# A change to a kernel

A Trainium2 kernel in raw Bass. Each change is traced through the code before it is run; then its result is given, and at the end why.

## The inputs

The reference program's inputs, by name, type and shape:

~~~text
x: float32 [4096, 128]
adj: float32 [4096, 4096]
L0_gnn_kernel: float32 [128, 128]
L0_gnn_bias: float32 [128]
L0_gnn_beta: float32 [4096]
L0_ffn_Wr: float32 [128, 64]
L0_ffn_br: float32 [64]
L0_ffn_W1: float32 [64, 128, 256]
L0_ffn_b1: float32 [64, 256]
L0_ffn_W2: float32 [64, 256, 128]
L0_ffn_b2: float32 [64, 128]
~~~

## The kernel

This version passes the check below. Parts that the changes do not touch are left out, as marked.

~~~python
from contextlib import ExitStack
import numpy as np
import concourse.bass as bass
from concourse import mybir
ALU = mybir.AluOpType
ACT = mybir.ActivationFunctionType
AX_X = mybir.AxisListType.X
F32 = mybir.dt.float32
F32R = mybir.dt.float32r
BF16 = mybir.dt.bfloat16
I32 = mybir.dt.int32
U32 = mybir.dt.uint32
P = 128
N = 4096
D = 128
H = 256
E = 64
K = 2
EPS = 1e-5
HC = H // P
TILES = N // P
GT = 4
NT = 2 * GT
GN = GT * P
TILES_OF = (4, 4, 4, 4, 4, 4, 4, 2, 1, 1)
GROUPS = len(TILES_OF)
FIRST_TILE = tuple(sum(TILES_OF[:g]) for g in range(GROUPS))
FULL = TILES_OF.index(2)
CJ = 4
CHUNKS = TILES // CJ
ROW = D + 4
ANSWER = D
PAD_DMAS = 8
PAD_RUN = 8
PAD_BLOCKS = P // PAD_RUN // PAD_DMAS
PADS = ((0, 0, 1, 0, 1, 0, 0, 1), (0, 1, 0, 1, 1, 1, 1, 0))
EXPERT_ROWS = N
NO_ANSWER = 1 << 20
SKIP = 1 << 21
B1_COL = H + HC * D
B2_COL = B1_COL + HC
WCOLS = B2_COL + 1
QUAD = 4
SLOTS = 8
SP_SLOTS = 4
BUFS, DEEP = 2, 4
LIST_BANK = 3
EARLY = 2 * SLOTS
REST_CAP = N * K // P + E
OCTETS = (EARLY + REST_CAP) // SLOTS
FIRST_SPLITS = (5, 6)
SPLITS = tuple((g, k) for g in range(GROUPS)
               for k in (FIRST_SPLITS if g == 0 else range(7) if g < FULL else range(3) if g == FULL else ()))
PARTS = 3
RING = 5
BATCHES = ((4, 4), (8, 4), (12, 8), (20, 8), (28, 4), (0, 4))
X_BEFORE = (1, 3, 4, 6)
OUT_CH = 4
OUT_STEPS = TILES // OUT_CH
def batch_of(j):
    return next(b for b, (first, count) in enumerate(BATCHES) if first <= j < first + count)
def half_made(b):
    return sum(count // 2 for _, count in BATCHES[:b])
def dve_half(b):
    first, count = BATCHES[b]
    return range(first, first + count // 2)
def act_half(b):
    first, count = BATCHES[b]
    return range(first + count // 2, first + count)
def z_made(j):
    b = batch_of(j)
    if j in dve_half(b):
        return "dve", half_made(b) + j - dve_half(b)[0] + 1
    return "act", half_made(b) + j - act_half(b)[0] + 1
def chunks_of(g):
    return CHUNKS * TILES_OF[g] // GT
def tiles_in_chunk(g):
    return TILES // chunks_of(g)
def chunk_order(g):
    own = FIRST_TILE[g] // tiles_in_chunk(g)
    return [k for k in range(chunks_of(g)) if k != own] + [own]
def chunk_no(g, k):
    return CHUNKS // GT * FIRST_TILE[g] + k
def group_and_chunk(n):
    g = next(g for g in range(GROUPS) if n < chunk_no(g, chunks_of(g)))
    return g, n - chunk_no(g, 0)
def is_split(g, k):
    return (g, k) in SPLITS
def split_no(g, k):
    return SPLITS.index((g, k))
def chunk_of_split(m):
    return chunk_no(*SPLITS[m])
def slot_of(g, k):
    return (chunk_no(g, k) + 1) % RING
def landed(g, k):
    return 16 * (chunk_no(g, k) // RING + 1)
def buffer_of(g):
    return FIRST_TILE[g] // GT % 2
def tiles_of(g):
    start = FIRST_TILE[g] % GT
    return range(start, start + TILES_OF[g])
def span_of(g):
    return slice(tiles_of(g)[0], tiles_of(g)[-1] + 1)
def columns_of(g):
    return slice(tiles_of(g)[0] * P, (tiles_of(g)[-1] + 1) * P)
def all_scattered(g):
    return sum(TILES_OF[h] for h in range(g + 1) if buffer_of(h) == buffer_of(g)) * K * 16
def lone_wait(eng, semaphore, value, passed):
    eng.wait_ge(semaphore, value)
    eng.sem_inc(passed, 1)
class Steps:
    def __init__(self, eng, sem):
        self.eng, self.sem, self.n = eng, sem, 0
    def after(self, instruction):
        instruction.then_inc(self.sem, 1)
        self.n += 1
        self.eng.wait_ge(self.sem, self.n)
def program(nc, x, adj_t, gnn_w, gnn_b, beta, wr, br, w_pack, out):
    rows = nc.dram_tensor("dispatched_rows", [E * EXPERT_ROWS, ROW], F32).ap()
    y_tok = nc.dram_tensor("expert_answers", [N * K, D], F32).ap()
    with ExitStack() as ctx:
        def sb(name, shape, dt=F32):
            return ctx.enter_context(nc.sbuf_tensor(name, shape, dt))
        def sem(name):
            return ctx.enter_context(nc.semaphore(name))
        def psum(name, cols):
            return ctx.enter_context(nc.psum_tensor(name, [P, cols], F32))
# ... lines 128 to 138 left out
        xt_ps = [rank_bank, spare_bank]
        up_ps = agg_ps
        down_ps = [pair[:, 0:512], pair[:, 512:1024], turn_ps[:], logit_bank[:]]
        last_ps = logit_bank
# ... lines 143 to 157 left out
        before = sb("before", [P, P], BF16)
# ... lines 159 to 208 left out
        table = sb("table", [2, P], I32)
        early_table = sb("early_table", [1, EARLY], I32)
        capped = sb("capped", [P, E])
        handled = sb("handled", [P, E])
# ... lines 213 to 218 left out
        def in_ring(cols, pattern, **sizes):
            nonlocal taken
            taken += cols
            assert taken <= RING * CJ * GN
            return ring[:, taken - cols:taken].rearrange(pattern, **sizes)
        w_sb = in_ring(SLOTS * WCOLS, "p (s c) -> p s c", s=SLOTS)
        xin = in_ring(SLOTS * ROW, "p (s c) -> p s c", s=SLOTS)
        xt_sb = sb("xt_sb", [P, 2, P])
        h_sb = in_ring(DEEP * HC * P, "p (b c t) -> p b c t", b=DEEP, c=HC)
        y_sb = in_ring(SLOTS * D, "p (s f) -> p s f", s=SLOTS)
        ans = sb("ans", [P, SLOTS], I32)
# ... lines 230 to 281 left out
        tile_in = [sem(f"tile_in{s}") for s in range(SLOTS)]
        x_turned = sem("x_turned")
        xt_ready = sem("xt_ready")
        up_done = sem("up_done")
        h_ready = sem("h_ready")
        down_done = sem("down_done")
        y_ready = sem("y_ready")
        y_out = [sem(f"y_out{s}") for s in range(SLOTS)]
        y_back = [sem(f"y_back{c}") for c in range(OUT_STEPS)]
        gates_done = sem("gates_done")
# ... lines 292 to 294 left out
        def quads_in_use(eng):
            return eng.value_load(table[1:2, 0:1], min_val=REST_CAP // 2 // QUAD, max_val=(EARLY + REST_CAP) // QUAD)
        def load_starts(engine, starts, first, tiles):
            return nc.values_load_multi_w_load_instructions(
                starts[0:1, bass.ds(first, tiles)], engines=[engine], min_val=0, max_val=E * EXPERT_ROWS - P)[1]
        def wait_full_scattered(eng):
            eng.wait_ge(scattered[buffer_of(FULL - 1)], all_scattered(FULL - 1))
            eng.wait_ge(scattered[buffer_of(FULL - 2)], all_scattered(FULL - 2))
        def wait_all_scattered(eng):
            eng.wait_ge(scattered[buffer_of(FULL - 1)], all_scattered(FULL - 1))
            eng.wait_ge(scattered[buffer_of(GROUPS - 1)], all_scattered(GROUPS - 1))
        def load_weights(eng, start, s):
            eng.dma_start(w_sb[:, s], w_pack[bass.ds(start // EXPERT_ROWS, 1)].rearrange("a p c -> (a p) c")).then_inc(tile_in[s], 16)
        def load_rows(eng, start, s):
            eng.dma_start(xin[:, s], rows[bass.ds(start, P), :]).then_inc(tile_in[s], 16)
        def load_tile(eng, start, s):
            load_weights(eng, start, s)
            load_rows(eng, start, s)
        def ahead(eng, turn, half, quads, steps):
            start, end = half * QUAD, half * QUAD + QUAD
            alike = end - max(distance for distance, _ in steps)
            def run(tiles, with_next):
                for s in tiles:
                    for distance, step in steps:
                        n = s + distance
                        if n < end or with_next:
                            if n < SLOTS:
                                step(turn, n)
                            else:
                                step(turn + 1, n - SLOTS)
            run(range(start, alike), False)
            with eng.If(turn * 2 + (half + 1) < quads):
                run(range(alike, end), True)
            with eng.If(turn * 2 + (half + 1) >= quads):
                run(range(alike, end), False)
        def ahead_once(turn, s, steps):
            for distance, step in steps:
                n = s + distance
                step(turn + n // SLOTS, n % SLOTS)
        def down_bank(turn, s):
            if isinstance(turn, int) and turn == 0 and s == LIST_BANK:
                return 0
            return s % DEEP
        SP, ACTIVATION = mybir.EngineType.SP, mybir.EngineType.Activation
        def group(g):
            return slice(FIRST_TILE[g], FIRST_TILE[g] + TILES_OF[g])
        block = ctx.enter_context(nc.Block())
        @block.sync
        def _(sp):
            x_tiles = x.rearrange("(p t) f -> p t f", p=P)
            def load_x(b):
                first, count = BATCHES[b]
                sp.dma_start(x_sb[:, first:first + count], x_tiles[:, first:first + count]).then_inc(x_in[b], 16)
            load_x(0)
            def load_chunk(g, k):
                before_n = chunk_no(g, k) - RING
                if before_n >= 0:
                    before_g, before_k = group_and_chunk(before_n)
                    if is_split(before_g, before_k):
                        sp.wait_ge(lo_ready, split_no(before_g, before_k) + 1)
                    else:
                        sp.wait_ge(chunk_used, before_n + 1)
                s = slot_of(g, k)
                sp.dma_start(adj_sb[:, s], adj_t[chunk_no(g, chunk_order(g)[k])]).then_inc(adj_in[s], 16)
            for k in range(CHUNKS):
                load_chunk(0, k)
                if k < len(X_BEFORE) - 1:
                    for b in range(X_BEFORE[k], X_BEFORE[k + 1]):
                        load_x(b)
                if k == 1:
                    sp.wait_ge(bias_zero, 1)
                    sp.dma_start(gnn_w_sb[:], gnn_w).then_inc(params_in, 16)
                    sp.dma_start(beta_sb[:], beta).then_inc(params_in, 16)
                    sp.dma_start(gnn_b_sb[P - 1:P, :], gnn_b.partition_broadcast(1)).then_inc(params_in, 16)
                    sp.dma_start(wr_sb[:], wr).then_inc(params_in, 16)
                    sp.dma_start(br_sb[:], br.partition_broadcast(P)).then_inc(params_in, 16)
            sp.wait_ge(consts, 1)
            blocks = rows.rearrange("(e s r) c -> e s (r c)", e=E, r=PAD_RUN)
            padded = 0
            for g in range(1, GROUPS):
                for k in range(chunks_of(g)):
                    load_chunk(g, k)
                    for _ in range(PADS[g - 1][k] if g <= len(PADS) else 0):
                        start = padded // PAD_BLOCKS % 2 * E
                        sp.dma_start(blocks[:, padded:padded + PAD_BLOCKS],
                                     pad_rows[start:start + E, None, :].to_broadcast([E, PAD_BLOCKS, PAD_RUN * ROW])).then_inc(prefilled, 16)
                        padded += PAD_BLOCKS
            assert padded == P // PAD_RUN
            def next_tile(start, turn, s):
                sp.wait_ge(down_done, turn * SLOTS + (s + 1 + DEEP))
                load_tile(sp, start, s)
            sp.wait_ge(early_table_ready, 1)
            starts = load_starts(SP, early_table, 0, SLOTS)
            sp.wait_ge(chunk_used, chunk_no(GROUPS - 1, 0))
            for s in range(SLOTS):
                load_weights(sp, starts[s], s)
            wait_full_scattered(sp)
            for s in range(SLOTS):
                load_rows(sp, starts[s], s)
            starts = load_starts(SP, early_table, SLOTS, SP_SLOTS)
            for s in range(SP_SLOTS):
                next_tile(starts[s], 0, s)
            sp.wait_ge(table_ready, 1)
            quads = quads_in_use(sp)
            wait_all_scattered(sp)
            with sp.Fori(1, OCTETS - 1) as turn:
                with sp.If(turn * 2 + 2 < quads):
                    starts = load_starts(SP, table, turn * SLOTS + (SLOTS - EARLY), SP_SLOTS)
                    for s in range(QUAD):
                        next_tile(starts[s], turn, s)
                    with sp.If(turn * 2 + 3 < quads):
                        for s in range(QUAD, SP_SLOTS):
                            next_tile(starts[s], turn, s)
            for s in range(SLOTS):
                sp.wait_ge(y_out[s], ((quads + (1 if s < QUAD else 0)) // 2) * 16)
            answers = y_tok.rearrange("(p t k) f -> p t k f", p=P, k=K)
            for c in range(OUT_STEPS):
                sp.dma_start(y_in[:, c * OUT_CH:(c + 1) * OUT_CH], answers[:, c * OUT_CH:(c + 1) * OUT_CH]).then_inc(y_back[c], 16)
            for c in range(OUT_STEPS):
                sp.wait_ge(o_ready, c + 1)
                sp.dma_start(out.rearrange("(p t) f -> p t f", p=P)[:, c * OUT_CH:(c + 1) * OUT_CH],
                             x_sb[:, c * OUT_CH:(c + 1) * OUT_CH]).then_inc(stored, 16)
            sp.wait_ge(stored, 16 * OUT_STEPS)
        @block.gpsimd
        def _(pool):
            own = Steps(pool, pool_own)
            pool.memset(eps_sb[:], EPS).then_inc(eps_ready, 1)
            pool.memset(ones_b[:], 1.0).then_inc(ones_ready, 1)
            pool.memset(z_sb[:, :, D - 1:D], 1.0).then_inc(z_ones, 1)
            pool.memset(gnn_b_sb[:], 0.0).then_inc(bias_zero, 1)
            pool.memset(ident[:], 0.0)
            pool.memset(last_row[:], 0.0)
            pool.memset(before[:], 0.0)
            pool.memset(ones_f[:], 1.0)
            pool.memset(seen[:], 0.0)
            own.after(pool.memset(payload[:, :, :, :, ANSWER + 1:ROW], 0.0))
            pool.affine_select(out=ident[:], in_=ident[:], compare_op=ALU.not_equal, fill=1.0, base=0,
                               pattern=[[-1, P]], channel_multiplier=1)
            pool.affine_select(out=last_row[:], in_=last_row[:], compare_op=ALU.not_equal, fill=1.0, base=1 - P,
                               pattern=[[0, P]], channel_multiplier=1)
            pool.affine_select(out=before[:], in_=before[:], compare_op=ALU.is_ge, fill=1.0, base=0,
                               pattern=[[-1, P]], channel_multiplier=1)
            pool.iota(iota_e[:], [[1, E]], base=0, channel_multiplier=0, allow_small_or_imprecise_dtypes=True)
            pool.iota(iota_back[:], [[0, 1]], base=-P, channel_multiplier=1, allow_small_or_imprecise_dtypes=True)
            pool.iota(iota_part[:], [[0, 1]], base=0, channel_multiplier=1, allow_small_or_imprecise_dtypes=True)
            pool.iota(answer_tab[:], [[K, TILES], [1, K]], base=0, channel_multiplier=TILES * K,
                      allow_small_or_imprecise_dtypes=True)
            own.after(pool.memset(pad_rows[:], 0.0))
            pool.memset(pad_rows[:].rearrange("p (r c) -> p r c", r=PAD_RUN)[:, :, ANSWER:ANSWER + 1], float(NO_ANSWER))
            own.after(pool.tensor_copy(gnn_wd[:, D:D + 1], last_row[:, 0:1]))
            pool.sem_inc(consts, 1)
            def low_z(b):
                first, count = BATCHES[b]
                pool.wait_ge(z_hi_ready, b + 1)
                for t in range(first, first + count, GT):
                    quad = slice(t, t + GT)
                    pool.tensor_tensor(z_lo[:, quad, :], z_sb[:, quad, :], z_hi[:, quad, :].bitcast(F32),
                                       ALU.subtract).then_inc(z_lo_ready, 1)
            for b in range(len(BATCHES)):
                low_z(b)
            def dispatch(g):
                b, span = buffer_of(g), span_of(g)
                if g <= FULL:
                    if g >= 2:
                        pool.wait_ge(scattered[b], all_scattered(g - 2))
                    whole = slice(g * GT, g * GT + GT)
                    own.after(pool.tensor_copy(payload[:, b, :, :, ANSWER], answer_tab[:, whole, :]))
                pool.wait_ge(mask_ready, g + 1)
                if TILES_OF[g] == GT:
                    own.after(pool.tensor_tensor(more[:], mask[:, b, 0:2, :], mask[:, b, 2:4, :], ALU.add))
                    own.after(pool.tensor_tensor(more[:, 0, :], more[:, 0, :], more[:, 1, :], ALU.add))
                elif TILES_OF[g] == 2:
                    own.after(pool.tensor_tensor(more[:, 0, :], mask[:, b, span.start, :], mask[:, b, span.start + 1, :], ALU.add))
                pool.wait_ge(rank_done, g + 1)
                if g == FULL:
                    pool.wait_ge(early_total_done, 1)
                added = more[:, 0, :] if TILES_OF[g] > 1 else mask[:, b, span.start, :]
                pool.tensor_tensor(seen[:], seen[:], added, ALU.add).then_inc(seen_ready, 1)
                pool.wait_ge(prefilled, 16 * PAD_DMAS)
# ... lines 474 to 481 left out
            def scatter_answers(turn, s):
                lone_wait(pool, y_ready, turn * SLOTS + (s + 1 + DEEP), passed)
                pool.indirect_dma_start(y_tok, bass.IndirectOffsetOnAxis(ap=ans[:, s:s + 1], axis=0),
                                        y_sb[:, s, :], None, bounds_check=N * K - 1,
                                        oob_is_err=False).then_inc(y_out[s], 16)
            for s in range(SLOTS):
                scatter_answers(0, s)
            pool.wait_ge(table_ready, 1)
            quads = quads_in_use(pool)
            with pool.Fori(1, OCTETS) as turn:
                for half in range(2):
                    with pool.If(turn * 2 + half < quads):
                        for s in range(half * QUAD, half * QUAD + QUAD):
                            scatter_answers(turn, s)
        @block.scalar
        def _(act):
# ... lines 498 to 500 left out
            def root_z(b):
                first, count = BATCHES[b]
                act.wait_ge(var0, b + 1)
                nc.scalar.activation(root0[:, first:first + count], mv0[:, first:first + count, 1], ACT.Sqrt,
                                     bias=eps_sb[:]).then_inc(std0, 1)
            def make_z(b):
                act.wait_ge(shift0, b + 1)
                for t in act_half(b):
                    nc.scalar.activation(z_sb[:, t, 0:D - 1], x_sb[:, t, 0:D - 1], ACT.Identity,
                                         bias=shift0_sb[:, t:t + 1], scale=rstd0[:, t:t + 1]).then_inc(z_by_act, 1)
            def high_z(b):
                first, count = BATCHES[b]
                act.wait_ge(z_by_act, half_made(b + 1))
                act.wait_ge(z_by_dve, half_made(b + 1))
                nc.scalar.copy(z_hi[:, first:first + count, :], z_sb[:, first:first + count, :]).then_inc(z_hi_ready, 1)
            root_z(0)
            for b in range(len(BATCHES)):
                make_z(b)
                if b + 1 < len(BATCHES):
                    root_z(b + 1)
                high_z(b)
            def round_chunk(g, k):
                if not is_split(g, k):
                    return
                act.wait_ge(adj_in[slot_of(g, k)], landed(g, k))
                m = split_no(g, k)
                if m >= PARTS:
                    act.wait_ge(chunk_used, chunk_of_split(m - PARTS) + 1)
                nc.scalar.copy(high[:, m % PARTS], adj_sb[:, slot_of(g, k)]).then_inc(hi_ready, 1)
            def copy_agg(g):
                act.wait_ge(chunk_used, chunk_no(g, chunks_of(g)))
                nc.scalar.copy(agg_sb[:, columns_of(g)], agg_ps[g % 2][:, 0:TILES_OF[g] * P]).then_inc(agg_copied, 1)
            def root(g):
                act.wait_ge(var1, g + 1)
                nc.scalar.activation(std[:, span_of(g)], mv[:, span_of(g), 1], ACT.Sqrt, bias=eps_sb[:]).then_inc(std1, 1)
            def normalise(g):
                act.wait_ge(shift_ready, g + 1)
                if 2 <= g <= FULL:
                    act.wait_ge(scattered[buffer_of(g)], all_scattered(g - 2))
                for n, t in enumerate(tiles_of(g), FIRST_TILE[g]):
                    last = nc.scalar.activation(payload[:, buffer_of(g), t, :, 0:D],
                                                x_sb[:, n:n + 1, :].to_broadcast([P, K, D]), ACT.Identity,
                                                bias=shift[:, t:t + 1], scale=rstd[:, t:t + 1])
                last.then_inc(z1_ready, 1)
            def copy_z1t(g):
                act.wait_ge(z1_turned, g + 1)
                nc.scalar.copy(z1t[:, columns_of(g)], turn_ps[:, columns_of(g)]).then_inc(z1t_ready, 1)
            for k in FIRST_SPLITS:
                round_chunk(0, k)
            for k in range(PARTS):
                round_chunk(1, k)
            for g in range(1, FULL + 1):
                copy_agg(g - 1)
                round_chunk(g, 3)
                root(g - 1)
                round_chunk(g, 4)
                normalise(g - 1)
                round_chunk(g, 5)
                copy_z1t(g - 1)
                round_chunk(g, 6)
                for k in range(PARTS):
                    if g < FULL:
                        round_chunk(g + 1, k)
            for g in range(FULL, GROUPS):
                if g == GROUPS - 2:
                    act.wait_ge(early_list_turned, 1)
                    nc.scalar.copy(early_table[:], early_ps[0:1, E:E + EARLY]).then_inc(early_table_ready, 1)
                copy_agg(g)
                root(g)
                normalise(g)
                copy_z1t(g)
            act.wait_ge(early_table_ready, 1)
            act.wait_ge(diff_ready, 1)
            nc.scalar.activation(ex[:], diff[:], ACT.Exp).then_inc(ex_ready, 1)
            act.sem_inc(y_ready, DEEP)
            def copy_y(turn, s):
                act.wait_ge(down_done, turn * SLOTS + (s + 1 + DEEP))
                nc.scalar.copy(y_sb[:, s, :], down_ps[down_bank(turn, s)][:, 0:D]).then_inc(y_ready, 1)
            starts = load_starts(ACTIVATION, early_table, SLOTS + SP_SLOTS, SLOTS - SP_SLOTS)
            for s in range(SLOTS):
                copy_y(0, s)
                if s >= SP_SLOTS:
                    load_tile(act, starts[s - SP_SLOTS], s)
            act.wait_ge(table_ready, 1)
            quads = quads_in_use(act)
            wait_all_scattered(act)
            def copy_octet(turn):
                for half in range(2):
                    with act.If(turn * 2 + half < quads):
                        for s in range(half * QUAD, half * QUAD + QUAD):
                            copy_y(turn, s)
            with act.Fori(1, OCTETS - 1) as turn:
                with act.If(turn * 2 + 3 < quads):
                    starts = load_starts(ACTIVATION, table, turn * SLOTS + (SLOTS + SP_SLOTS - EARLY), SLOTS - SP_SLOTS)
                    for s in range(SLOTS):
                        copy_y(turn, s)
                        if s >= SP_SLOTS:
                            load_tile(act, starts[s - SP_SLOTS], s)
                with act.If(turn * 2 + 3 >= quads):
                    copy_octet(turn)
            copy_octet(OCTETS - 1)
            act.wait_ge(gates_done, 1)
            for c in range(OUT_STEPS):
                act.wait_ge(y_back[c], 16)
                for t in range(c * OUT_CH, (c + 1) * OUT_CH):
                    last = nc.scalar.activation(y_in[:, t, 1, :], y_in[:, t, 1, :], ACT.Identity, scale=gates[:, t, 1:2])
                last.then_inc(scaled, 1)
        @block.vector
        def _(dve):
            own = Steps(dve, dve_own)
            v = nc.vector
            def spread_x(b):
                first, count = BATCHES[b]
                dve.wait_ge(x_in[b], 16)
                for t in range(count):
                    last = v.bn_stats(stats0[:, b % 2, t, :], x_sb[:, first + t, :])
                own.after(last)
                for t in range(count):
                    last = v.bn_aggr(mv0[:, first + t, :], stats0[:, b % 2, t, :])
                last.then_inc(var0, 1)
            def make_z(b):
                first, count = BATCHES[b]
                tiles = slice(first, first + count)
                dve.wait_ge(std0, b + 1)
                own.after(v.reciprocal(rstd0[:, tiles], root0[:, tiles]))
                v.scalar_tensor_tensor(out=shift0_sb[:, tiles], in0=mv0[:, tiles, 0], scalar=-1.0, in1=rstd0[:, tiles],
                                       op0=ALU.mult, op1=ALU.mult).then_inc(shift0, 1)
                for t in dve_half(b):
                    v.tensor_scalar(z_sb[:, t, 0:D - 1], x_sb[:, t, 0:D - 1], mv0[:, t, 0:1], rstd0[:, t:t + 1],
                                    ALU.subtract, ALU.mult).then_inc(z_by_dve, 1)
            spread_x(0)
            for b in range(len(BATCHES)):
                if b + 1 < len(BATCHES):
                    spread_x(b + 1)
                make_z(b)
            def low_part(g, k):
                if not is_split(g, k):
                    return
                m = split_no(g, k)
                dve.wait_ge(hi_ready, m + 1)
                v.tensor_tensor(low[:, m % PARTS], adj_sb[:, slot_of(g, k)], high[:, m % PARTS].bitcast(F32),
                                ALU.subtract).then_inc(lo_ready, 1)
            def residual(g):
                dve.wait_ge(gnn_done, g + 1)
                if TILES_OF[g] == GT:
                    own.after(v.reciprocal(scale[:], gnn_ps[:, :, :, D]))
                else:
                    half, some = tiles_of(g)[0] // 2, slice(tiles_of(g)[0] % 2, tiles_of(g)[-1] % 2 + 1)
                    own.after(v.reciprocal(scale[:, half, some], gnn_ps[:, half, some, D]))
                for n, t in enumerate(tiles_of(g), FIRST_TILE[g]):
                    last = v.scalar_tensor_tensor(out=x_sb[:, n, :], in0=gnn_ps[:, t // 2, t % 2, 0:D],
                                                  scalar=scale[:, t // 2, t % 2:t % 2 + 1], in1=x_sb[:, n, :],
                                                  op0=ALU.mult, op1=ALU.add)
                own.after(last)
                for n, t in enumerate(tiles_of(g), FIRST_TILE[g]):
                    last = v.bn_stats(stats[:, t, :], x_sb[:, n, :])
                own.after(last)
                for t in tiles_of(g):
                    last = v.bn_aggr(mv[:, t, :], stats[:, t, :])
                last.then_inc(var1, 1)
            def shifts(g):
                dve.wait_ge(std1, g + 1)
                span = span_of(g)
                own.after(v.reciprocal(rstd[:, span], std[:, span]))
                v.scalar_tensor_tensor(out=shift[:, span], in0=mv[:, span, 0], scalar=-1.0, in1=rstd[:, span],
                                       op0=ALU.mult, op1=ALU.mult).then_inc(shift_ready, 1)
            def add_diag(g):
                k = chunks_of(g) - 1
                dve.wait_ge(adj_in[slot_of(g, k)], landed(g, k))
                chunk = adj_sb[:, slot_of(g, k), :].rearrange("p (u n) -> p u n", u=tiles_in_chunk(g))
                for t in range(TILES_OF[g]):
                    own_rows = chunk[:, (FIRST_TILE[g] + t) % tiles_in_chunk(g), t * P:(t + 1) * P]
                    n = FIRST_TILE[g] + t
                    v.scalar_tensor_tensor(out=own_rows, in0=ident[:], scalar=beta_sb[:, n:n + 1], in1=own_rows,
                                           op0=ALU.mult, op1=ALU.add).then_inc(diag_added, 1)
# ... lines 676 to 690 left out
            def place(g):
                dve.wait_ge(rank_done, g + 1)
                span = span_of(g)
                for k in range(K):
                    last = v.tensor_tensor(work[:, span, k, :], hot[:, span, k, :], rank_ps[:, span], ALU.mult)
                own.after(last)
                own.after(v.tensor_reduce(rank[:, span], work[:, span], AX_X, ALU.add))
                v.scalar_tensor_tensor(out=slot[:, buffer_of(g), span], in0=top_i[:, span, 0:K], scalar=float(EXPERT_ROWS),
                                       in1=rank[:, span], op0=ALU.mult, op1=ALU.add).then_inc(slots_ready, 1)
# ... lines 700 to 737 left out
                choose(g - 1)
                if g < FULL:
                    low_part(g + 1, 0)
                place(g - 1)
                if g < FULL:
                    low_part(g + 1, 1)
                    low_part(g + 1, 2)
            residual(FULL)
            shifts(FULL)
            add_diag(FULL + 1)
            list_early()
            choose(FULL)
            for g in range(FULL + 1, GROUPS):
                residual(g)
                if g + 1 < GROUPS:
                    add_diag(g + 1)
                    place(g - 1)
                    shifts(g)
                else:
                    shifts(g)
                    place(g - 1)
                choose(g)
            place(GROUPS - 1)
            v.tensor_tensor(diff[:], top[:, :, 1], top[:, :, 0], ALU.subtract).then_inc(diff_ready, 1)
            def list_counts():
                dve.wait_ge(total_done, 1)
                v.tensor_scalar(spare[:], last_ps[:, 0:E], float(-P), 0.0, ALU.add, ALU.max)
                own.after(v.tensor_scalar(cnt_i[:], last_ps[:, 0:E], float(P - 1), None, ALU.add))
                own.after(v.tensor_scalar(tiles_i[:], cnt_i[:], 7, None, ALU.logical_shift_right))
                own.after(v.tensor_copy(tiles_f[:], tiles_i[:]))
                own.after(v.tensor_tensor(tiles_f[:], tiles_f[:], handled[:], ALU.subtract))
            total = upto[:, E - 1:E]
            def list_totals():
                own.after(v.tensor_tensor_scan(upto[:], tiles_f[:], ones_f[:, 0:E], 0.0, ALU.add, ALU.mult))
                v.tensor_scalar(past[:], upto[:], iota_part[:], None, ALU.is_le)
                v.scalar_tensor_tensor(out=lw[:], in0=upto[:], scalar=iota_part[:], in1=upto[:], op0=ALU.is_le, op1=ALU.mult)
                v.tensor_tensor(in_use, iota_part[:], total, ALU.is_lt)
                own.after(v.tensor_scalar(q_i[:, 0:1], total, float(EARLY + QUAD - 1), None, ALU.add))
                v.tensor_scalar(q_i[:, 1:2], q_i[:, 0:1], 2, None, ALU.logical_shift_right)
                own.after(v.tensor_reduce(expert, past[:], AX_X, ALU.add))
            def list_experts():
                v.tensor_reduce(first, lw[:], AX_X, ALU.max)
                v.scalar_tensor_tensor(out=own_handled[:], in0=iota_e[:], scalar=expert, in1=handled[:], op0=ALU.is_equal, op1=ALU.mult)
                own.after(v.scalar_tensor_tensor(out=own_spare[:], in0=iota_e[:], scalar=expert, in1=spare[:], op0=ALU.is_equal, op1=ALU.mult))
                v.tensor_reduce(latest, own_spare[:], AX_X, ALU.add)
                own.after(v.tensor_reduce(held, own_handled[:], AX_X, ALU.add))
            def list_starts():
                own.after(v.tensor_tensor(base, first, held, ALU.subtract))
                own.after(v.tensor_scalar(wanted, iota_part[:], base, float(P), ALU.subtract, ALU.mult))
                own.after(v.tensor_tensor(taken_row, wanted, latest, ALU.min))
                own.after(v.scalar_tensor_tensor(out=start_row, in0=expert, scalar=float(EXPERT_ROWS), in1=taken_row,
                                                 op0=ALU.mult, op1=ALU.add))
                v.tensor_tensor(lst[:, 0:1], start_row, in_use, ALU.mult)
                v.tensor_copy(lst[:, 1:2], q_i[:, 1:2])
                own.after(v.tensor_tensor(again, wanted, taken_row, ALU.subtract))
                own.after(v.tensor_scalar(again, again, float(-P), in_use, ALU.add, ALU.mult))
                own.after(v.tensor_scalar(again_diag[:], ident[:], again, None, ALU.mult))
                dve.sem_inc(list_ready, 1)
            def list_to_tables():
                dve.wait_ge(list_turned, 1)
                v.tensor_copy(table[:], last_ps[0:2, 0:P]).then_inc(table_ready, 1)
                v.tensor_scalar(skip_tab[:, EARLY:EARLY + P], last_ps[:, P:2 * P], iota_back[:], float(SKIP), ALU.is_gt, ALU.mult).then_inc(skip_ready, 1)
            def make_gates():
                dve.wait_ge(ex_ready, 1)
                own.after(v.tensor_scalar(den[:], ex[:], 1.0, None, ALU.add))
                own.after(v.reciprocal(den[:], den[:]))
                v.tensor_copy(gates[:, :, 0], den[:])
                own.after(v.tensor_tensor(gates[:, :, 1], ex[:], den[:], ALU.mult))
                dve.sem_inc(gates_done, 1)
            dve.sem_inc(xt_ready, BUFS)
            dve.sem_inc(h_ready, BUFS)
            def copy_xt(turn, s):
                dve.wait_ge(x_turned, turn * SLOTS + (s + 1 + BUFS))
                dve.wait_ge(up_done, turn * SLOTS + (s + 1))
                v.tensor_copy(xt_sb[:, s % 2, :], xt_ps[s % 2][:, 0:P]).then_inc(xt_ready, 1)
            def relu(turn, s):
                if not isinstance(turn, int) or turn > 0:
                    dve.wait_ge(y_out[s], turn * 16)
                v.tensor_tensor(ans[:, s:s + 1], xin[:, s, ANSWER:ANSWER + 1],
                                skip_tab[:, bass.ds(turn * SLOTS + s, 1)], ALU.add)
                dve.wait_ge(up_done, turn * SLOTS + (s + 1 + BUFS))
                dve.wait_ge(down_done, turn * SLOTS + (s + 1))
                for c in range(HC):
                    last = v.tensor_scalar(h_sb[:, s % DEEP, c, :], up_ps[s % 2][:, c * P:(c + 1) * P],
                                           w_sb[:, s, B1_COL + c:B1_COL + c + 1], 0.0, ALU.add, ALU.max)
                last.then_inc(h_ready, 1)
            steps = [(1, relu), (3, copy_xt)]
            copy_xt(0, 0)
            copy_xt(0, 1)
            relu(0, 0)
            copy_xt(0, 2)
            for s in range(SLOTS):
                ahead_once(0, s, steps)
                if s == 0:
                    list_counts()
                if s == 1:
                    list_totals()
                if s == 2:
                    list_experts()
                if s == 3:
                    list_starts()
                if s == 5:
                    list_to_tables()
                if s == 6:
                    make_gates()
            dve.wait_ge(skip_ready, 1)
            dve.wait_ge(table_ready, 1)
            quads = quads_in_use(dve)
            with dve.Fori(1, OCTETS) as turn:
                for half in range(2):
                    with dve.If(turn * 2 + half < quads):
                        ahead(dve, turn, half, quads, steps)
            for c in range(OUT_STEPS):
                tiles = range(c * OUT_CH, (c + 1) * OUT_CH)
                dve.wait_ge(y_back[c], 16)
                for t in tiles:
                    last = v.scalar_tensor_tensor(out=x_sb[:, t, :], in0=y_in[:, t, 0, :], scalar=gates[:, t, 0:1],
                                                  in1=x_sb[:, t, :], op0=ALU.mult, op1=ALU.add)
                own.after(last)
                dve.wait_ge(scaled, c + 1)
                xs = x_sb[:, tiles[0]:tiles[-1] + 1, :]
                v.tensor_tensor(xs, xs, y_in[:, tiles[0]:tiles[-1] + 1, 1, :], ALU.add).then_inc(o_ready, 1)
        @block.tensor
        def _(pe):
            mm = nc.tensor.matmul
            def warm(products, where):
                for _ in range(products):
                    mm(where[:, 0:512], ones_b[:], ones_b[:, None, :].to_broadcast([P, GT, P]), start=True, stop=True)
            pe.wait_ge(ones_ready, 1)
            warm(14, spare_bank)
            pe.wait_ge(z_ones, 1)
            def gnn(g):
                if g > 0:
                    pe.wait_ge(var1, g)
                pe.wait_ge(wd_ready, 1)
                pe.wait_ge(agg_copied, g + 1)
                for t in tiles_of(g):
                    last = mm(gnn_ps[:, t // 2, t % 2, :], agg_sb[:, t * P:(t + 1) * P], gnn_wd[:], start=True, stop=True)
                last.then_inc(gnn_done, 1)
            def turn_z1(g):
                pe.wait_ge(z1_ready, g + 1)
                for t in tiles_of(g):
                    last = nc.tensor.transpose(turn_ps[:, t * P:(t + 1) * P], payload[:, buffer_of(g), t, 0, 0:D], ident[:])
                last.then_inc(z1_turned, 1)
            def router(g):
                pe.wait_ge(z1t_ready, g + 1)
                for t in tiles_of(g):
                    last = mm(logit_ps[:, t, :], z1t[:, t * P:(t + 1) * P], wr_sb[:], start=True, stop=True)
                last.then_inc(logits_done, 1)
            def ranks(g):
                pe.wait_ge(mask_ready, g + 1)
                if g > 0:
                    pe.wait_ge(seen_ready, g)
                span, count = span_of(g), TILES_OF[g]
                own = mask[:, buffer_of(g), span]
                mm(rank_ps[:, span], before[:], own, start=True, stop=False)
                last = mm(rank_ps[:, span], ones_b[:], seen[:, None, :].to_broadcast([P, count, E]), start=False, stop=(count == 1))
                for t in range(1, count):
                    last = mm(rank_ps[:, span.start + t:span.stop, :], ones_b[:], own[:, t - 1:t, :].to_broadcast([P, count - t, E]),
                              start=False, stop=(t == count - 1))
                last.then_inc(rank_done, 1)
            def whole_chunk(g, k, step):
                pe.wait_ge(adj_in[slot_of(g, k)], landed(g, k))
                if k == chunks_of(g) - 1:
                    pe.wait_ge(diag_added, FIRST_TILE[g] + TILES_OF[g])
                count = tiles_in_chunk(g)
                chunk = adj_sb[:, slot_of(g, k), :].rearrange("p (u n) -> p u n", u=count)
                for u in range(count):
                    j = chunk_order(g)[k] * count + u
                    step(k * count + u, j)
                    last = mm(agg_ps[g % 2][:, 0:TILES_OF[g] * P], z_sb[:, j, :], chunk[:, u, :],
                              start=(k + u == 0), stop=(k + 1 == chunks_of(g) and u + 1 == count))
                last.then_inc(chunk_used, 1)
# ... lines 911 to 926 left out
            def no_step(_, j):
                pass
            def z_here(_, j):
                maker, made = z_made(j)
                pe.wait_ge(z_by_dve if maker == "dve" else z_by_act, made)
            for k in range(CHUNKS):
                if is_split(0, k):
                    pe.wait_ge(z_lo_ready, k + 1)
                    split_chunk(0, k, no_step)
                else:
                    whole_chunk(0, k, z_here)
                if k == CHUNKS // 2:
# ... lines 939 to 942 left out
            def total_early():
                pe.wait_ge(seen_ready, FULL)
                mm(early_ps[:, 0:E], ones_b[:], seen[:], start=True, stop=True).then_inc(early_total_done, 1)
            def turn_early_list():
                pe.wait_ge(early_list_ready, 1)
                nc.tensor.transpose(early_ps[0:2, E:E + P], early_lst[:], ident[:]).then_inc(early_list_turned, 1)
            def step_full(g, j):
                if j == 2:
                    gnn(g - 1)
                if j == 16:
                    turn_z1(g - 1)
                if j == 20:
                    router(g - 1)
                if j == 28:
                    ranks(g - 1)
            def step_half(j):
                if j == 2:
                    gnn(FULL - 1)
                if j == 20:
                    turn_z1(FULL - 1)
                if j == 23:
                    router(FULL - 1)
                if j == 30:
                    ranks(FULL - 1)
            def step_next(j):
                if j == 3:
                    gnn(FULL)
                if j == 5:
                    total_early()
                if j == 19:
                    turn_z1(FULL)
                if j == 22:
                    router(FULL)
                if j == 30:
                    turn_early_list()
            def step_last(j):
                if j == 2:
                    gnn(FULL + 1)
                if j == 5:
                    ranks(FULL)
                if j == 14:
                    turn_z1(FULL + 1)
                if j == 17:
                    router(FULL + 1)
                if j == 24:
                    ranks(FULL + 1)
            for g in range(1, GROUPS):
                def step(j, _):
                    if g < FULL:
                        step_full(g, j)
                    elif g == FULL:
                        step_half(j)
                    elif g == FULL + 1:
                        step_next(j)
                    else:
                        step_last(j)
                for k in range(chunks_of(g)):
                    (split_chunk if is_split(g, k) else whole_chunk)(g, k, step)
            gnn(GROUPS - 1)
            turn_z1(GROUPS - 1)
            router(GROUPS - 1)
            ranks(GROUPS - 1)
            pe.sem_inc(x_turned, BUFS)
            pe.sem_inc(up_done, BUFS)
            pe.sem_inc(down_done, DEEP)
            def turn_x(turn, s):
                pe.wait_ge(tile_in[s], turn * 32 + 32)
                pe.wait_ge(xt_ready, turn * SLOTS + (s + 1))
                nc.tensor.transpose(xt_ps[s % 2][:, 0:P], xin[:, s, 0:D], ident[:]).then_inc(x_turned, 1)
            def up(turn, s):
                pe.wait_ge(xt_ready, turn * SLOTS + (s + 1 + BUFS))
                pe.wait_ge(h_ready, turn * SLOTS + (s + 1))
                for c in range(HC):
                    last = mm(up_ps[s % 2][:, c * P:(c + 1) * P], w_sb[:, s, c * P:(c + 1) * P], xt_sb[:, s % 2, :],
                              start=True, stop=True)
                last.then_inc(up_done, 1)
            def down(turn, s):
                pe.wait_ge(y_ready, turn * SLOTS + (s + 1))
                if isinstance(turn, int) and turn == 0 and s == LIST_BANK:
                    pe.wait_ge(y_ready, DEEP + 1)
                if isinstance(turn, int) and turn == 0 and s == DEEP:
                    pe.wait_ge(y_ready, DEEP + s)
                y = down_ps[down_bank(turn, s)][:, 0:D]
                mm(y, w_sb[:, s, B2_COL:B2_COL + 1].to_broadcast([P, P]), ident[:], start=True, stop=False)
                pe.wait_ge(h_ready, turn * SLOTS + (s + 1 + BUFS))
                for c in range(HC):
                    last = mm(y, h_sb[:, s % DEEP, c, :], w_sb[:, s, H + c * D:H + (c + 1) * D],
                              start=False, stop=(c == HC - 1))
                last.then_inc(down_done, 1)
            turn_x(0, 0)
            turn_x(0, 1)
# ... lines 1034 to 1037 left out
            mm(last_ps[:, 0:E], ones_b[:], seen[:], start=True, stop=True).then_inc(total_done, 1)
            steps = [(3, turn_x), (0, down), (2, up)]
            for s in range(SLOTS):
                if s == SLOTS - 1:
                    pe.wait_ge(skip_ready, 1)
                ahead_once(0, s, steps)
                if s == 4:
                    pe.wait_ge(list_ready, 1)
# ... lines 1046 to 1049 left out
            with pe.Fori(1, OCTETS) as turn:
                for half in range(2):
                    with pe.If(turn * 2 + half < quads):
                        ahead(pe, turn, half, quads, steps)
def kernel(x, adj, L0_gnn_kernel, L0_gnn_bias, L0_gnn_beta, L0_ffn_Wr, L0_ffn_br, L0_ffn_W1, L0_ffn_b1, L0_ffn_W2, L0_ffn_b2):
    import concourse.bacc as bacc
# ... lines 1056 to 1062 left out
    w1 = a(L0_ffn_W1)
    w2 = a(L0_ffn_W2).reshape(E, HC, P, D).transpose(0, 2, 1, 3).reshape(E, P, HC * D)
    b1 = a(L0_ffn_b1).reshape(E, HC, P).transpose(0, 2, 1)
    b2 = a(L0_ffn_b2).reshape(E, P, 1)
    arrays = {
# ... lines 1068 to 1073 left out
    args = [nc.dram_tensor(name, v.shape, mybir.dt.from_np(v.dtype), kind="ExternalInput").ap() for name, v in arrays.items()]
    out = nc.dram_tensor("out", [N, D], F32, kind="ExternalOutput").ap()
# ... lines 1076 to 1079 left out
~~~

## The check

Each version is built for the chip and then run in the instruction-level simulator with its race detector on. The run must end, and the outputs must be finite and agree with the reference within bounds. A version can fail by a data race, a semaphore race, a deadlock, NaN or inf, wrong values, a read of memory that it has not written, or a refusal by the build. The simulator fills memory that was never written with NaN and refuses most reads of bytes that still belong to an earlier tile.

## Change 1, to the kernel above

~~~diff
--- before.py
+++ after.py
@@ -391,9 +391,10 @@
             wait_full_scattered(sp)
             for s in range(SLOTS):
                 load_rows(sp, starts[s], s)
-            starts = load_starts(SP, early_table, SLOTS, SP_SLOTS)
-            for s in range(SP_SLOTS):
-                next_tile(starts[s], 0, s)
+            for half in range(2):
+                starts = load_starts(SP, early_table, SLOTS + half * QUAD, QUAD)
+                for n in range(QUAD):
+                    next_tile(starts[n], 0, half * QUAD + n)
             sp.wait_ge(table_ready, 1)
             quads = quads_in_use(sp)
             wait_all_scattered(sp)
@@ -576,11 +577,18 @@
             def copy_y(turn, s):
                 act.wait_ge(down_done, turn * SLOTS + (s + 1 + DEEP))
                 nc.scalar.copy(y_sb[:, s, :], down_ps[down_bank(turn, s)][:, 0:D]).then_inc(y_ready, 1)
-            starts = load_starts(ACTIVATION, early_table, SLOTS + SP_SLOTS, SLOTS - SP_SLOTS)
+            def relu_by_act(s):
+                act.wait_ge(up_done, s + 1 + BUFS)
+                act.wait_ge(down_done, s + 1)
+                for c in range(HC):
+                    last = nc.scalar.activation(h_sb[:, s % DEEP, c, :], up_ps[s % 2][:, c * P:(c + 1) * P], ACT.Relu,
+                                                bias=w_sb[:, s, B1_COL + c:B1_COL + c + 1])
+                last.then_inc(h_ready, 1)
+            relu_by_act(0)
             for s in range(SLOTS):
+                if s + 1 < SLOTS:
+                    relu_by_act(s + 1)
                 copy_y(0, s)
-                if s >= SP_SLOTS:
-                    load_tile(act, starts[s - SP_SLOTS], s)
             act.wait_ge(table_ready, 1)
             quads = quads_in_use(act)
             wait_all_scattered(act)
@@ -810,24 +818,34 @@
                 dve.wait_ge(x_turned, turn * SLOTS + (s + 1 + BUFS))
                 dve.wait_ge(up_done, turn * SLOTS + (s + 1))
                 v.tensor_copy(xt_sb[:, s % 2, :], xt_ps[s % 2][:, 0:P]).then_inc(xt_ready, 1)
-            def relu(turn, s):
-                if not isinstance(turn, int) or turn > 0:
-                    dve.wait_ge(y_out[s], turn * 16)
+            def address(turn, s):
                 v.tensor_tensor(ans[:, s:s + 1], xin[:, s, ANSWER:ANSWER + 1],
                                 skip_tab[:, bass.ds(turn * SLOTS + s, 1)], ALU.add)
+            def relu(turn, s):
+                dve.wait_ge(y_out[s], turn * 16)
+                address(turn, s)
                 dve.wait_ge(up_done, turn * SLOTS + (s + 1 + BUFS))
                 dve.wait_ge(down_done, turn * SLOTS + (s + 1))
                 for c in range(HC):
                     last = v.tensor_scalar(h_sb[:, s % DEEP, c, :], up_ps[s % 2][:, c * P:(c + 1) * P],
                                            w_sb[:, s, B1_COL + c:B1_COL + c + 1], 0.0, ALU.add, ALU.max)
                 last.then_inc(h_ready, 1)
+            def address_and_copy_xt(s):
+                dve.wait_ge(x_turned, s + 1 + BUFS)
+                address(0, s)
+                copy_xt(0, s)
             steps = [(1, relu), (3, copy_xt)]
-            copy_xt(0, 0)
-            copy_xt(0, 1)
-            relu(0, 0)
-            copy_xt(0, 2)
+            address_and_copy_xt(0)
+            address_and_copy_xt(1)
+            address_and_copy_xt(2)
             for s in range(SLOTS):
-                ahead_once(0, s, steps)
+                if s + 3 < SLOTS:
+                    address_and_copy_xt(s + 3)
+                elif s + 1 < SLOTS:
+                    copy_xt(1, s + 3 - SLOTS)
+                else:
+                    dve.wait_ge(h_ready, SLOTS + BUFS)
+                    ahead_once(0, s, steps)
                 if s == 0:
                     list_counts()
                 if s == 1:
~~~

### Trace

1. The diff, in order.
   - SP: the turn-1 loads now cover slots 0..7 from `early_table` columns 8..15, in two batches. Touches `w_sb`, `xin`, `tile_in[s]`, `down_done`.
   - ACT: the early `load_tile` for slots 4..7 goes, and `relu_by_act(s)` is added. It reads `up_ps[s % 2]` and `w_sb`, writes `h_sb[s % DEEP]`, and increments `h_ready`.
   - DVE: `address` is split out of `relu`; turn-0 addresses move before `copy_xt(0, s)`.
   - DVE: the turn-0 loop no longer runs `relu(0, s)`. At s=7 there is a wait `h_ready >= SLOTS + BUFS`, then `relu(1, 0)` and `copy_xt(1, 2)`.

2. SP indices. half=0 loads columns 8..11 and half=1 columns 12..15 of `[1, EARLY]` with EARLY=16. Slots are `half * QUAD + n` = 0..7, the columns ACT used before included (SLOTS + SP_SLOTS = 12). Each load holds four starts, as the removed one did. No index leaves the table.

3. Does SP overwrite a tile still in use? Slot s waits `down_done >= s + 5`; PE gave 4 at first, so `down(0, s)` is finished. That matmul waited `h_ready >= s + 3`, which is 2 from DVE plus s+1 from ACT, so the bias read of `w_sb[:, s]` is over. ACT waited for `up(0, s)`, which waited for `xt_ready >= s + 3`, incremented by `copy_xt(0, s)`. `address(0, s)` stands before that copy on the DVE queue, which the Trainium skill calls strict FIFO. The old code rested the same WAR on `address` preceding the relu on that queue; here the chain is longer but unbroken.

4. Are the rows ready when SP reads them? `wait_full_scattered(sp)` precedes these loads, and `early_table_ready` precedes the table reads. ACT's later loads still follow its `wait_all_scattered(act)`.

5. `tile_in[s]`, s in 4..7: turn 0 SP reaches 32, turn 1 SP reaches 64, turn 2 ACT reaches 96. Can ACT's increments satisfy PE's wait for 64? ACT issues the turn-2 load after `copy_y(1, s)`, which waits for `down(1, s)`, which follows `turn_x(1, s)` and its wait for 64. The increments of 96 therefore come after that wait has passed.

6. `h_ready` now has two producers. DVE adds 2 at first. ACT's first increment follows `up_done >= 3`, so `up(0, 0)` is done, and it had waited `h_ready >= 1`, which only DVE's 2 could meet. ACT then gives 3..10. DVE's next increment is in `relu(1, 0)`, after its wait for 10. So values 1..2 are DVE, 3..10 ACT, 11 on DVE, in a fixed order. `down(0, 7)` waits 10 and `up(1, 0)` waits 9, both ACT values.

7. `h_sb` reuse. `relu_by_act(4)` writes slot 0 after `down_done >= 5`, that is `down(0, 0)`. s=7 waits 8, `down(0, 3)`. Then DVE `relu(1, 0)` waits `down_done >= 9`, `down(0, 4)`, the last reader of slot 0; ACT's writes precede through `h_ready >= 10`.

8. `up_ps` banks. ACT reads parity s%2 after `up(0, s)`; PE rewrites that parity in `up(0, s+2)`, which waits `h_ready >= s + 3`, the same relu. For s=6, `up(1, 0)` waits 9, ACT's seventh increment. DVE does not read `up_ps` before the wait for 10, so no ACT-DVE collision arises on these banks. Meanwhile `copy_xt` reads `rank_bank` and `spare_bank`, and `copy_y(0, 3)` is routed to bank index 0 by `down_bank`, away from the list in `last_ps`. `down(0, 7)` enters that bank only after `skip_ready`.

9. Does ACT's interleaving deadlock? ACT order: relu 0, relu 1, y 0, relu 2, y 1, ..., relu 7, y 6, y 7. PE step s: `turn_x(s+3)`, `down(s)`, `up(s+2)`.
   - First: relu 1 needs `up(0, 1)`, issued before PE's loop in the left-out lines 1034 to 1037 (the loop begins at `up(0, 2)`); y 0 needs `down(0, 0)` at step 0, fed by relu 0.
   - Middle: `down(0, 3)` waits `y_ready >= 5`, y 0. `down(0, 4)` waits 8, y 3. Before y 3 stands relu 4, needing `up_done >= 7` (`up(0, 4)`, step 2) and `down_done >= 5`. All earlier than step 4. Then `up(0, 6)` needs `h_ready >= 7`, relu 4, already issued.
   - Last: relu 7 needs `up_done >= 10`, `up(0, 7)` at step 5, and `down(0, 3)`. y 7 needs `down(0, 7)` at step 7.

10. DVE against PE. At s=3 DVE handles x tile 6: `x_turned >= 9` from PE step 3, and `up_done >= 7` from step 2. It then runs `list_starts`, so `list_ready` comes without needing PE past its step-4 wait. At s=4 tile 7 needs `turn_x(0, 7)`, in PE step 4 ahead of that wait, and `up(0, 5)`. At s=5 `copy_xt(1, 0)` needs `turn_x(1, 0)` at PE step 5, which needs `tile_in[0] >= 64`; SP gave it after `down(0, 0)`. Then `list_to_tables` gives `skip_ready`. PE step 7 needs that, and DVE has not yet reached its wait for `h_ready >= 10`. That wait needs only relu 7, met from PE step 5. `relu(1, 0)` then needs `up_done >= 11` from PE step 6. SP's slot 7 waits for `down(0, 7)` last, and no turn-0 step needs that tile. No cycle.

11. Could `address(0, s)` read unloaded `xin`? `address_and_copy_xt` waits `x_turned >= s + 3`, so `turn_x(0, s)` is done, which waited `tile_in[s] >= 32` for both DMAs. `skip_tab` columns 0..7 are read slightly earlier than before. Their writer is not printed (`list_early` is partly left out); only two x copies and their waits used to stand in front. `address(1, 0)` at s=7 has `copy_xt(1, 0)` before it and reads column 8.

12. `ans` to the scatter: `y_ready >= s + 5` follows `copy_y(0, s)`, `down`, relu, `up`, `xt_ready`, hence `address(0, s)`. Dropping the integer-turn test from `relu` is harmless, since it is now called only with turn 1 or more; `y_out[0] >= 16` comes from Pool's scatter of slot 0.

13. Values and legality. The Trainium skill gives ACTIVATE as func(scale * in + bias), so Relu with a `[P, 1]` bias equals add then max with 0. ScalarE may read PSUM and write SBUF. Relu sits in every table set, so the preceding Exp costs no correctness. The first `h_sb` write, in ring space shared with the adjacency chunks, follows `up(0, 0)`, which comes after every chunk's matmuls on PE and after SP's weight load into that ring.

14. Weighing. No fault was reached. The riskiest access is the split ownership of `h_ready` and `h_sb` between ACT and DVE; `dve.wait_ge(h_ready, SLOTS + BUFS)` closes it. The early `address` reads are closed by the `x_turned` wait. What remains is the unseen `skip_tab` writer and the unseen PE lines. The forecast is that the version should pass.

Verdict before the run: it passes the check (chance of passing: 88 in 100).

### Result

The version passed the check. It also gave the right result on a Trainium2 chip.

## Why change 1 passed

A near version failed with a semaphore race:

~~~text
SemaphoreRace: DVE (I-2634) increments semaphore 171:h_ready from 10 to 11 and is not ordered after PE (I-4175)'s wait for it >= 10, which can be met by Activation (I-1560) (incremented it to 10) and also by this update: on hardware the wait may pass after either.
~~~

From that version to this one:

~~~diff
--- before.py
+++ after.py
@@ -845,4 +845,5 @@
                     copy_xt(1, s + 3 - SLOTS)
                 else:
+                    dve.wait_ge(h_ready, SLOTS + BUFS)
                     ahead_once(0, s, steps)
                 if s == 0:
~~~

The risky place is `h_ready`, which in turn 0 changes producer. DVE adds 2, the eight `relu_by_act` calls bring it to 10, and DVE's `relu(1, 0)` brings it to 11. PE's `down(0, 7)` waits for 10 before it reads `h_sb` slot 3, which `relu_by_act(7)` writes.

The waits inside `relu(1, 0)` do not order it after that write. `up_done >= 11` is met by `up(1, 0)`, which PE issues one step before `down(0, 7)`, and `down_done >= 9` is met by `down(0, 4)`. Without another wait, DVE's increment could arrive while ACT had given only seven. The count would then reach 10 with slot 3 not yet rewritten.

`dve.wait_ge(h_ready, SLOTS + BUFS)` waits for 10, so ACT's eighth increment always comes before DVE's first relu increment. The near version lacks only this line. Its message names DVE's 10 to 11, Activation's increment to 10 and a PE wait for 10. That wait is likely the one in `down(0, 7)`; `up(1, 1)` also waits for 10.

The deciding rule, that an increment which a wait does not count, but which could meet it in place of one that it counted, must be ordered after that wait or after the increments that it counted, fits the message. In the kernel before the change DVE made every `h_ready` increment from one in-order queue. The near version on a chip: not run.

The trace in hindsight. The forecast was right. Step 6 decided it: it recounts the producers as 1..2 DVE, 3..10 ACT, 11 on DVE, and ties DVE's increment to "after its wait for 10". Step 14 names the same line as the closure. Step 6 omits that `up(1, 1)` also waits for 10, and does not show that `up_done >= 11` alone would be too weak.

Step 9 rested on left-out lines for `up(0, 0)` and `up(0, 1)`, and step 11 left the writer of `skip_tab` unseen. The simulator run found no race or unwritten read there, and the separate chip run gave the right result.

To carry over. When a change hands a counting semaphore from one engine to another partway, check, for each wait that does not count the new producer's first increment, that this increment is ordered after the wait or after the increments that the wait counted. Waits on other semaphores, such as `up_done` here, may be met earlier.
